# A change to a kernel

A Trainium2 kernel in Tile. Each change is traced through the code before it is run; then its result is given, and at the end why.

## The inputs

From the reference program:

~~~python
kernel_name = 'mk_decoder_preln_d2_seqx_r4_bdb4b0'
~~~

The reference program's inputs, by name, type and shape:

~~~text
x: float32 [32, 128, 256]
ctx_1024: float32 [32, 128, 256]
L0_attn_Wq: float32 [256, 256]
L0_attn_bq: float32 [256]
L0_attn_Wk: float32 [256, 256]
L0_attn_bk: float32 [256]
L0_attn_Wv: float32 [256, 256]
L0_attn_bv: float32 [256]
L0_xattn_W_Q: float32 [16, 256, 16]
L0_xattn_W_K: float32 [16, 256, 16]
L0_xattn_W_V: float32 [16, 256, 16]
L0_xattn_g_w: float32 [256, 256]
L0_xattn_g_b: float32 [256]
L0_xattn_out_w: float32 [256, 256]
L0_xattn_out_b: float32 [256]
L0_ffn_Wg: float32 [256, 8]
L0_ffn_W1: float32 [8, 256, 512]
L0_ffn_W2: float32 [8, 256, 512]
L0_ffn_W3: float32 [8, 512, 256]
L1_attn_omega_proj_w: float32 [2016, 256]
L1_attn_omega_proj_b: float32 [2016]
L1_attn_omega_out_w: float32 [256, 64]
L1_attn_omega_out_b: float32 [256]
L1_attn_vq_proj_in_w: float32 [64, 256]
L1_attn_vq_proj_in_b: float32 [64]
L1_attn_vq_proj_out_w: float32 [256, 64]
L1_attn_vq_proj_out_b: float32 [256]
L1_attn_codebook: float32 [64, 64]
L1_attn_omega_mix: float32 []
L1_attn_vq_mix: float32 []
L1_attn_norm_w: float32 [256]
L1_xattn_Wq: float32 [256, 256]
L1_xattn_bq: float32 [256]
L1_xattn_Wk: float32 [256, 16]
L1_xattn_bk: float32 [16]
L1_xattn_Wv: float32 [256, 16]
L1_xattn_bv: float32 [16]
L1_ffn_routing_W: float32 [8, 256]
L1_ffn_expert_bias: float32 [8]
L1_ffn_sW1: float32 [256, 128]
L1_ffn_sb1: float32 [128]
L1_ffn_sW2: float32 [128, 256]
L1_ffn_sb2: float32 [256]
L1_ffn_rW1: float32 [8, 256, 128]
L1_ffn_rb1: float32 [8, 128]
L1_ffn_rW2: float32 [8, 128, 256]
L1_ffn_rb2: float32 [8, 256]
~~~

## The kernel

This version passes the check below. Parts that the changes do not touch are left out, as marked.

~~~python
from contextlib import ExitStack
import concourse.bass as bass
from concourse import mybir
from concourse._compat import with_exitstack
from concourse.masks import make_identity
F32 = mybir.dt.float32
I32 = mybir.dt.int32
AF = mybir.ActivationFunctionType
ALU = mybir.AluOpType
AX = mybir.AxisListType
P = 128
B = 32
D = 256
NC = D // P
GB = 4
NG = B // GB
GT = GB * P
H = 16
HD = 16
E = 8
FF0 = 512
NF0 = FF0 // P
OM = 64
NBLK = 2 * B + E - 1
NX = 2 * NC * FF0 + NF0 * D
NREG = 12
REGION = (B + 1) * P
W = D + 2
# ... lines 29 to 41 left out
class K:
    def __init__(self, ctx, tc, ins, out):
        self.ctx, self.tc, self.nc, self.ins, self.out = ctx, tc, tc.nc, ins, out
        nc = self.nc
        self.const = const = ctx.enter_context(tc.tile_pool(name="const", bufs=1))
        self.ps = ctx.enter_context(
            tc.tile_pool(name="ps", bufs=4, space=bass.MemoryType.PSUM)
        )
        self.lnp = ctx.enter_context(tc.tile_pool(name="ln", bufs=2))
        self.n = 0
        self.x = [const.tile([P, GB, D], F32, name=f"x{g}", tag=f"x{g}") for g in range(NG)]
        self.load_x(0)
        self.rows = self.load("rows", [1, N_ROWS1])
        self.cols = self.load("cols", [P, N_COLS])
        self.ident = const.tile([P, P], F32, name="ident", tag="ident")
        make_identity(nc, self.ident)
        self.ones = const.tile([1, P], F32, name="ones", tag="ones")
# ... lines 59 to 65 stand in the diff
        ]
        self.vp = [
            const.tile([P, GB, 2 * HD], F32, name=f"vp{g}", tag=f"vp{g}") for g in range(NG)
# ... lines 69 to 72 left out
    def load(self, name, shape):
        t = self.const.tile(shape, F32, name=f"w_{name}", tag=f"w_{name}")
        self.nc.sync.dma_start(out=t, in_=self.ins[name])
        return t
    def load_x(self, g):
        src = self.ins["x"].rearrange("b p d -> p b d")
        self.nc.sync.dma_start(out=self.x[g], in_=src[:, g * GB : (g + 1) * GB, :])
    def load_rest(self):
# ... lines 81 to 87 stand in the diff
        self.wE = self.load("wE", [P, NC, 2 * D])
        self.wr1 = self.load("wr1", [P, NC, E])
        self.rw1 = self.load("rw1", [P, E, NC, P])
# ... lines 91 to 97 stand in the diff
        o, n = ROWS[name]
        if o < N_ROWS1:
            return self.rows[0:1, o : o + n]
# ... lines 101 to 107 left out
    def bank(self, shape, tag="m"):
        self.n += 1
        return self.ps.tile(shape, F32, name=f"ps{self.n}", tag=tag)
# ... lines 111 to 114 left out
    def project(self, out, xT, w, i, bias=None):
        for c in range(NC):
            self.nc.tensor.matmul(
                out, lhsT=xT[:, c, i * P : (i + 1) * P], rhs=w(c),
                start=c == 0, stop=c == NC - 1 and bias is None,
            )
        if bias is not None:
            self.bias_mm(out, bias)
    def stats(self, g):
        nc = self.nc
        x = self.x[g]
        st = self.lnp.tile([P, GB, 6], F32, name="ln_st")
        mv = self.lnp.tile([P, GB, 2], F32, name="ln_mv")
        ve = self.lnp.tile([P, GB], F32, name="ln_ve")
        rs = self.lnp.tile([P, GB], F32, name="ln_rs")
        for i in range(GB):
            nc.vector.bn_stats(st[:, i, :], x[:, i, :])
            nc.vector.bn_aggr(mv[:, i, :], st[:, i, :])
# ... lines 133 to 138 stand in the diff
            inst = self.nc.vector.tensor_scalar(
                h[:, i, 0:D], self.x[g][:, i, :], mv[:, i, 0:1], rs[:, i : i + 1], ALU.subtract, ALU.mult
            ).ins
            self.order(inst, behind)
        return h
    def order(self, inst, behind):
        if behind is not None:
            self.tc.add_manual_dep(
                inst, behind.name,
                mybir.DependencyInfo(mybir.DependencyClass.NoSync, mybir.DependencyReason.DATA),
# ... lines 149 to 179 stand in the diff
        self.k, self.nc, self.name, self.p1, self.p2 = k, nc, name, p1, p2
        self.tri = self.tile([P, P], "tri")
        nc.sync.dma_start(out=self.tri, in_=k.ins["before"])
        consts = self.tile([P, E + NBLK + 2 * B + 1], "consts")
        nc.sync.dma_start(out=consts, in_=k.ins["cconst"])
        o = [0, E, E + NBLK, E + NBLK + B, E + NBLK + B + 1, E + NBLK + 2 * B + 1]
        self.region, self.blocks, self.starts, self.part, self.tok = (
            consts[:, a:b] for a, b in zip(o, o[1:])
        )
        self.ones = self.tile([P, P], "ones")
        nc.vector.memset(self.ones, 1.0)
        self.cum = self.tile([P, B + 1, E], "cum")
# ... lines 192 to 198 stand in the diff
        nc.vector.memset(empty[:, D:], -1.0)
        for e in range(E):
            to = self.xs[e * REGION : (e + 1) * REGION, :].rearrange("(n p) w -> p n w", p=P)
            nc.sync.dma_start(out=to, in_=empty.unsqueeze(1).to_broadcast([P, REGION // P, W]))
        self.ys = pd.tile([(NBLK + 2 * B) * P, D], F32, name=f"{name}_ys", tag=f"{name}_ys")
    def tile(self, shape, name, dtype=F32):
        return self.p1.tile(shape, dtype, name=f"{self.name}_{name}", tag=f"{self.name}_{name}")
    def work(self, shape, name, dtype=F32):
# ... lines 207 to 226 stand in the diff
        self.both = self.work([P, GB, E], "both")
        nc.vector.tensor_add(self.both, self.sel[0], self.sel[1])
        for i in range(GB):
            b = g * GB + i
            nc.vector.tensor_add(self.cum[:, b + 1, :], self.cum[:, b, :], self.both[:, i, :])
        return top
    def scatter(self, table, key, src, rows):
        inst = self.nc.gpsimd.indirect_dma_start(
            out=table, out_offset=bass.IndirectOffsetOnAxis(ap=rows, axis=0), in_=src, in_offset=None,
        ).ins
        key = f"{self.name}_{key}"
        self.k.tc.declare_no_dep(inst, group=key, reason="every row that is read is written once")
        self.k.tc.add_to_no_dep_group(key, inst)
        return inst
    def place(self, g, h):
        nc = self.nc
        pp = self.k.bank([P, GB, E])
        nc.tensor.matmul(pp, lhsT=self.tri, rhs=self.both, start=True, stop=False)
        nc.tensor.matmul(pp, lhsT=self.ones, rhs=self.cum[:, g * GB : (g + 1) * GB, :], start=False, stop=True)
        at = self.work([P, GB, E], "at")
        nc.vector.tensor_add(at, pp, self.region.unsqueeze(1).to_broadcast([P, GB, E]))
        m = self.work([P, GB, E], "m")
        self.rows = []
        for n in range(2):
            nc.vector.tensor_mul(m, self.sel[n], at)
            row = self.work([P, GB], f"row{n}")
            nc.vector.tensor_reduce(row, m, AX.X, ALU.add)
            rowi = self.work([P, GB], f"rowi{n}", I32)
            nc.vector.tensor_copy(rowi, row)
            self.rows.append(rowi)
    def store(self, h, i, behind=None):
# ... lines 258 to 263 stand in the diff
        nc.tensor.matmul(pn, lhsT=self.ones, rhs=self.cum[:, B, :], start=True, stop=True)
        count = self.tile([P, E], "count")
        nc.vector.tensor_copy(count, pn)
        need = self.tile([P, E, B], "need")
        nc.vector.tensor_tensor(
            need, count.unsqueeze(2).to_broadcast([P, E, B]),
            self.starts.unsqueeze(1).to_broadcast([P, E, B]), ALU.is_gt,
        )
        nb = self.tile([P, E], "nb")
# ... lines 273 to 277 left out
        M = E - 1
        over = lambda v: v.unsqueeze(1).to_broadcast([P, NBLK, M])
# ... lines 280 to 302 left out
    def load_regs(self, b0):
        why = "counts of tokens, held to the table's range by min and max on the chip"
        n = min(NREG, NBLK - b0)
        load = self.nc.values_load_multi_w_load_instructions
        _, es = load(
# ... lines 308 to 310 left out
        _, rs = load(
# ... lines 312 to 320 left out
    def address(self, j, xb):
        at = self.work([P, 1], "to")
# ... lines 323 to 325 left out
        to = self.work([P, 1], "toi", I32)
# ... lines 327 to 330 left out
    def collect(self, g, yg):
        n = GB * 2 * P
        src = self.ys[NBLK * P + g * n : NBLK * P + (g + 1) * n, :].rearrange("(i p n) d -> p i n d", p=P, n=2)
        self.nc.sync.dma_start(out=yg, in_=src)
# ... lines 335 to 341 stand in the diff
    def __init__(self, k, g, pool):
        self.k, self.g, self.pool = k, g, pool
        self.disp = k.disp
        self.stats = k.stats(g)
    def tile(self, shape, name, **kw):
        return self.pool.tile(shape, F32, name=f"{self.name}_{name}", **kw)
    def norm(self, behind=None):
        self.h = self.tile([P, GB, W], "h", bufs=2)
        self.k.normed(self.g, self.h, self.stats, behind)
# ... lines 351 to 366 stand in the diff
        gs = slice(g * GB, (g + 1) * GB)
# ... lines 368 to 421 stand in the diff
        for c in range(NC):
# ... lines 423 to 445 stand in the diff
        tc.tile_pool(name="a1", bufs=1) as p1,
        tc.tile_pool(name="a2", bufs=2) as p2,
    ):
        wA = p1.tile([P, NC, 3 * D], F32, name="a_w")
        nc.scalar.dma_start(out=wA, in_=k.ins["wA"])
        k.load_rest()
        later()
        for g in range(NG):
            h = k.layernorm(g)
            hT = k.transposed(p2.tile([P, NC, GT], F32, name="a_hT"), h)
            soft = {}
            for what, w0 in (("k", D), ("v", 2 * D)):
                e = p2.tile([P, NC, GB, P], F32, name=f"a_e{what}")
                rs = p2.tile([P, NC, GB], F32, name=f"a_rs{what}")
# ... lines 460 to 477 left out
            ek, rk = soft["k"]
            ev, rv = soft["v"]
            nc.vector.tensor_scalar_mul(rk, rk, 1.0 / 16.0)
            eq = p2.tile([P, GB, D], F32, name="a_eq")
# ... lines 482 to 497 left out
            for c in range(NC):
                pt = k.bank([P, GB, P])
# ... lines 500 to 508 left out
            for i2 in range(GB // 2):
                pt = k.bank([P, 2, D])
# ... lines 511 to 544 left out
def stage_b(k, p1):
    nc, tc = k.nc, k.tc
    PR = H // 2
    with (
        tc.tile_pool(name="b2", bufs=2) as p2,
        tc.tile_pool(name="b3", bufs=3) as p3,
        tc.tile_pool(name="c2", bufs=1) as pc,
    ):
        trig, decay, ob = k.trig, k.decay, k.ob
# ... lines 554 to 577 left out
            def norm(self, behind=None):
                self.h = k.normed(self.g, k.lnp.tile([P, GB, D], F32, name="h"), self.stats, behind)
            def turn(self):
                k.transposed(self.cT, self.c)
                k.transposed(self.hT, self.h)
# ... lines 583 to 601 left out
            def project(self):
                i = self.i
                pqk = k.bank([P, 2 * D])
                k.project(pqk[:, 0:D], self.group.hT, lambda c: k.wb("q", c), i)
                k.project(pqk[:, D : 2 * D], self.group.cT, lambda c: k.wb("k", c), i)
                pv = k.bank([P, D + HD])
                for c in range(NC):
                    nc.tensor.matmul(
                        pv, lhsT=self.group.cT[:, c, i * P : (i + 1) * P], rhs=k.wb("v", c),
                        start=c == 0, stop=False,
                    )
                k.bias_mm(pv[:, D : D + HD], "E_bv")
                ra = p2.tile([P, 2 * D], F32, name="b_ra")
                rb = p2.tile([P, 2 * D], F32, name="b_rb")
                nc.vector.tensor_mul(ra, pqk, cos)
                pairs = pqk.rearrange("p (m two) -> p m two", two=2)
                rb2 = rb.rearrange("p (m two) -> p m two", two=2)
                for u in range(2):
                    nc.vector.tensor_mul(rb2[:, :, u], pairs[:, :, 1 - u], sin2[:, :, u])
                self.qk = p2.tile([P, 2 * D], F32, name="b_qk")
                nc.gpsimd.tensor_tensor(self.qk, ra, rb, ALU.add)
                pairs = pv[:, 0:D].rearrange("p (m s d) -> p m s d", s=2, d=HD)
                for s in range(2):
                    nc.scalar.copy(self.v[:, s, :, s, :], pairs[:, :, s, :])
                nc.scalar.copy(k.vp[self.g][:, i, 0:HD], pv[:, D : D + HD])
            def turn(self):
                pt = k.bank([P, 2, NC, P])
                for s in range(2):
                    for c in range(NC):
                        o = s * D + c * P
                        nc.tensor.transpose(pt[:, s, c, :], self.qk[:, o : o + P], k.ident)
                self.qT = p2.tile([P, NC, P], F32, name="b_qT")
                nc.scalar.copy(self.qT, pt[:, 0])
                self.kT = p2.tile([P, NC, 2, P], F32, name="b_kT")
                for s in range(2):
                    nc.scalar.activation(
                        self.kT[:, :, s, :], pt[:, 1], AF.Copy, scale=k.col("parity", s)
                    )
# ... lines 640 to 667 left out
            def norm(self):
                pt = k.bank([P, D])
                for c in range(NC):
                    nc.tensor.transpose(pt[:, c * P : (c + 1) * P], self.rT[:, c, :], k.ident)
                self.ret = p3.tile([P, H, HD], F32, name="b_ret")
                nc.scalar.copy(self.ret, pt.rearrange("p (h d) -> p h d", d=HD))
                sq = p2.tile([P, H, HD], F32, name="b_sq")
                nc.scalar.activation(sq, self.ret, AF.Square)
                var = p2.tile([P, H], F32, name="b_var")
                nc.vector.tensor_reduce(var, sq, AX.X, ALU.add)
                nc.vector.tensor_scalar(var, var, 1.0 / HD, GN_EPS, ALU.mult, ALU.add)
                rs = p2.tile([P, H], F32, name="b_rs")
                k.rsqrt(rs, var, H)
                self.last = nc.gpsimd.tensor_tensor(
                    self.ret, self.ret, rs.unsqueeze(2).to_broadcast([P, H, HD]), ALU.mult
                ).ins
                xs = k.x[self.g][:, self.i, :]
                k.order(nc.gpsimd.tensor_tensor(xs, xs, ob, ALU.add).ins, self.last)
# ... lines 686 to 752 left out
def stage_c(k):
    nc, tc = k.nc, k.tc
    with (
        tc.tile_pool(name="c1", bufs=1) as p1,
        tc.tile_pool(name="c3", bufs=3) as p3,
    ):
# ... lines 759 to 765 left out
        class Block:
# ... lines 767 to 770 left out
            def turn(self):
                pt = k.bank([P, NC, P])
                for c in range(NC):
                    nc.tensor.transpose(pt[:, c, :], self.xb[:, c * P : (c + 1) * P], k.ident)
                self.xT = p3.tile([P, NC, P], F32, name="c_xT")
                nc.scalar.copy(self.xT, pt)
# ... lines 777 to 788 left out
            def turn_hidden(self):
# ... lines 790 to 792 left out
                self.hid = p3.tile([P, NF0, P], F32, name="c_hid", bufs=2)
                nc.vector.tensor_copy(self.hid, ph)
            def down(self):
                py = k.bank([P, D])
                for f in range(NF0):
                    nc.tensor.matmul(
                        py, lhsT=self.hid[:, f, :], rhs=weights(self.j, 2 * NC * FF0 + f * D, D),
# ... lines 800 to 804 left out
        with tc.manual_schedule(engines={mybir.EngineType.PE, mybir.EngineType.SP}):
# ... lines 806 to 810 left out
            for j in range(NBLK):
                this, nxt, far = (live.get(j + n) for n in range(3))
# ... lines 813 to 823 left out
    with tc.tile_pool(name="cy", bufs=2) as p2:
        for g in range(NG):
            d.collect(g, p2.tile([P, GB, 2, D], F32, name="c_yg"))
def stage_d(k, later):
    nc, tc = k.nc, k.tc
    NE = OM * OM
    with (
        tc.tile_pool(name="d1", bufs=1) as p1,
        ExitStack() as late,
    ):
# ... lines 834 to 845 left out
        with tc.tile_pool(name="dw", bufs=1) as pw:
# ... lines 847 to 883 left out
        p2 = late.enter_context(tc.tile_pool(name="d2", bufs=2))
        G = p1.tile([OM, B, OM], F32, name="d_G")
        NB = 8
        for b8 in range(B // NB):
# ... lines 888 to 899 left out
            nc.vector.tensor_add(
                G[:, bs, :], om[:, bs, :],
                k.ident[0:OM, 0:OM].unsqueeze(1).to_broadcast([OM, NB, OM]),
            )
            nc.vector.scalar_tensor_tensor(G[:, bs, :], m2, -0.5, G[:, bs, :], ALU.mult, ALU.add)
            nc.vector.scalar_tensor_tensor(G[:, bs, :], pc, 1.0 / 6.0, G[:, bs, :], ALU.mult, ALU.add)
        def normalized(v, n, name):
# ... lines 907 to 913 stand in the diff
            nc.vector.tensor_scalar_mul(vn, v, ss)
            return vn
        def flipped(v, n, name):
            pt = k.bank([OM, n])
            nc.tensor.transpose(pt, v, k.ident[0:n, 0:n])
            t = p1.tile([OM, n], F32, name=f"d_t{name}")
            nc.vector.tensor_copy(t, pt)
# ... lines 921 to 936 left out
        nc.vector.tensor_add(sc, sc, w["iota"])
# ... lines 938 to 949 left out
        add = p1.tile([OM, D], F32, name="d_add")
# ... lines 951 to 956 left out
        for g in range(NG):
            y = ys[g]
            pt = k.bank([OM, GB, P])
# ... lines 960 to 973 left out
            ss = p2.tile([P, GB], F32, name="d_ss")
            rs = p2.tile([P, GB], F32, name="d_rs")
            for i2 in range(GB // 2):
                pl = k.bank([P, 2, D], "s")
# ... lines 978 to 994 left out
def stage_e(k):
    nc, tc = k.nc, k.tc
    J = R = 4
    with (
        tc.tile_pool(name="e1", bufs=1) as p1,
        tc.tile_pool(name="e2", bufs=2) as p2,
        tc.tile_pool(name="f1", bufs=2) as pf,
    ):
        pads = []
        for i in range(2):
# ... lines 1005 to 1010 stand in the diff
                self.stats = k.stats(g)
# ... lines 1012 to 1020 stand in the diff
                    nc.tensor.matmul(
                        pq, lhsT=k.wE[:, c, j * P : (j + 1) * P], rhs=self.hT[:, c, :],
                        start=c == 0, stop=c == NC - 1,
                    )
                nc.scalar.activation(self.qT[:, j], pq, AF.Identity, bias=k.col("E_bq", j))
        class Seq:
# ... lines 1027 to 1029 left out
            def largest(self):
                ps = [k.bank([P, J, P], "s") for _ in range(R)]
                for j in range(J):
                    for r in range(R):
                        rows = slice(32 * r, 32 * r + HD)
# ... lines 1035 to 1042 left out
            def less(self):
                pm = k.bank([P, J, P])
                flat = self.pad.rearrange("p m d -> p (m d)")
                for j in range(J):
                    nc.tensor.transpose(pm[:, j, :], flat[:, j * P : (j + 1) * P], k.ident)
                self.qm = p2.tile([P, J, P], F32, name="e_qm")
                self.less_by = nc.vector.tensor_add(self.qm, pm, self.group.qT[:, :, self.i, :]).ins
            def scores(self):
                self.e = p2.tile([P, R, J, P], F32, name="e_e")
                for r in range(R):
# ... lines 1053 to 1059 stand in the diff
                    rows = slice(32 * c, 32 * c + 32)
                    nc.tensor.matmul(
                        po[rows], lhsT=k.vp[self.g][:, self.i, :], rhs=self.e[:, :, :, rows],
                        start=True, stop=True,
# ... lines 1064 to 1066 left out
            def back(self):
                pt = k.bank([P, 4, 4, 32])
# ... lines 1069 to 1074 left out
                nc.vector.reciprocal(rc, pt[:, :, :, HD])
                t = p2.tile([P, D], F32, name="e_t")
                self.last = nc.vector.tensor_mul(
                    t.rearrange("p (c q d) -> p q c d", c=4, q=4), pt[:, :, :, 0:HD],
                    rc.unsqueeze(3).to_broadcast([P, 4, 4, HD]),
                ).ins
                xs = k.x[self.g][:, self.i, :]
# ... lines 1082 to 1092 stand in the diff
                    seqs[b] = Seq(groups[b // GB], b % GB)
# ... lines 1094 to 1110 stand in the diff
                    this.scores()
                if before:
# ... lines 1113 to 1146 stand in the diff
        tc.tile_pool(name="f2", bufs=1) as p1,
        tc.tile_pool(name="f3", bufs=3) as p3,
    ):
        hot = p1.tile([E, NBLK], F32, name="f_hot")
        nc.vector.tensor_scalar(hot, d.be[0:E, :], d.part[0:E, :], None, ALU.is_equal)
        pb = k.bank([P, NBLK])
        nc.tensor.matmul(pb, lhsT=k.rb1, rhs=hot, start=True, stop=True)
        bias = p1.tile([P, NBLK], F32, name="f_bias")
        nc.vector.tensor_copy(bias, pb)
        class Block:
# ... lines 1157 to 1161 left out
            def turn(self):
                pt = k.bank([P, NC, P])
                for c in range(NC):
                    nc.tensor.transpose(pt[:, c, :], self.xb[:, c * P : (c + 1) * P], k.ident)
                self.xT = p3.tile([P, NC, P], F32, name="f_xT")
                nc.scalar.copy(self.xT, pt)
                self.to = d.address(self.j, self.xb)
            def up(self):
# ... lines 1170 to 1177 left out
            def turn_hidden(self):
                ph = k.bank([P, P], "s")
                nc.tensor.transpose(ph, self.u, k.ident)
                self.hid = p3.tile([P, P], F32, name="f_hb")
                nc.scalar.activation(self.hid, ph, AF.Silu, bias=bias[:, self.j : self.j + 1])
            def down(self):
                py = k.bank([P, D])
                nc.tensor.matmul(
                    py, lhsT=self.hid, rhs=k.rw2[:, self.at, :].rearrange("p n f -> p (n f)"),
                    start=True, stop=True,
                )
# ... lines 1189 to 1201 stand in the diff
    with tc.tile_pool(name="fy", bufs=4) as p2:
        for g in range(NG):
            d.collect(g, p2.tile([P, GB, 2, D], F32, name="f_yg"))
            store(k, g)
def store(k, g):
    to = k.out.rearrange("b p d -> p b d")
    k.nc.sync.dma_start(out=to[:, g * GB : (g + 1) * GB, :], in_=k.x[g])
def stages_abc(k):
    tc = k.tc
    with (
        tc.tile_pool(name="r1", bufs=1) as p1,
        tc.tile_pool(name="r2", bufs=2) as p2,
        tc.tile_pool(name="rd", bufs=1, space=bass.MemoryType.DRAM) as pd,
    ):
        with tc.tile_pool(name="b1", bufs=1) as pb:
# ... lines 1217 to 1222 left out
def stages_def(k):
    tc = k.tc
    k.load_late()
    with (
        tc.tile_pool(name="g1", bufs=1) as p1,
        tc.tile_pool(name="g2", bufs=2) as p2,
        tc.tile_pool(name="gd", bufs=1, space=bass.MemoryType.DRAM) as pd,
# ... lines 1230 to 1241 left out
def constants():
    import numpy as np
    L = P
    base = (np.arange(0, HD, 2) + 0.4 * HD) / (1.4 * HD)
    power = (np.arange(-(L // 2), L - L // 2) / 512.0)[:, None]
    scale = base[None, :] ** power
    half = HD // 2
    ang = np.arange(L)[:, None] * (1.0 / 10000.0 ** (np.arange(half) / half))[None, :]
    sin, cos = np.sin(ang), np.cos(ang)
    sign = np.array([-1.0, 1.0])
    trig = np.empty((L, 2, 2, H, half, 2))
    for n, s in enumerate((scale, 1.0 / scale)):
        trig[:, 0, n] = (cos * s)[:, None, :, None]
        trig[:, 1, n] = (sin * s)[:, None, :, None] * sign
    gammas = 1.0 - np.exp(np.linspace(np.log(1.0 / 32.0), np.log(1.0 / 512.0), H))
# ... lines 1257 to 1263 stand in the diff
    cconst = np.concatenate([np.arange(E) * REGION, np.arange(NBLK), np.arange(B) * P])
# ... lines 1265 to 1271 stand in the diff
    a = {n: np.asarray(v) for n, v in inputs.items()}
    def chunks(w):
        return w.reshape(NC, P, -1).transpose(1, 0, 2)
    heads = lambda w: w.transpose(1, 0, 2).reshape(D, H * HD)
    rep_w = np.zeros((D, 4, 2 * HD), np.float32)
    rep_w[:, :, :HD] = a["L1_xattn_Wk"][:, None, :]
    rep_b = np.zeros((4, 2 * HD), np.float32)
# ... lines 1279 to 1287 left out
    bu = np.zeros((OM, OM), np.float32)
    bu[up_r, up_c] = a["L1_attn_omega_proj_b"]
    rows = np.concatenate([
        a["L0_attn_bq"], a["L1_xattn_bv"], a["L1_attn_vq_proj_in_b"], a["L1_attn_vq_proj_out_b"],
    ])[None, :]
    cols = np.concatenate([
        a["L0_attn_bk"].reshape(NC, P).T, a["L0_attn_bv"].reshape(NC, P).T, rep_b.reshape(P, 1),
# ... lines 1295 to 1300 stand in the diff
        wA=chunks(np.concatenate([a["L0_attn_Wq"].T, a["L0_attn_Wk"].T, a["L0_attn_Wv"].T], axis=1)),
        wB=chunks(np.concatenate([
            heads(a["L0_xattn_W_Q"]), heads(a["L0_xattn_W_K"]), heads(a["L0_xattn_W_V"]), a["L1_xattn_Wv"],
            rep_w.reshape(D, P), a["L0_xattn_g_w"].T, a["L0_xattn_out_w"].T,
        ], axis=1)),
        outb=np.broadcast_to(a["L0_xattn_out_b"], (P, D)),
        wg0=chunks(a["L0_ffn_Wg"]),
        wx=np.concatenate([
# ... lines 1309 to 1315 left out
        ob=np.broadcast_to(a["L1_attn_omega_out_b"], (OM, D)),
        normw=np.broadcast_to(a["L1_attn_norm_w"], (P, D)),
        mix=np.broadcast_to(np.stack([a["L1_attn_omega_mix"], a["L1_attn_vq_mix"]]).reshape(1, 2), (P, 2)),
        wE=chunks(spread(a["L1_xattn_Wq"])),
        wr1=chunks(a["L1_ffn_routing_W"].T),
# ... lines 1321 to 1327 stand in the diff
    return {n: np.ascontiguousarray(v) for n, v in out.items()}
def kernel(**inputs):
    import concourse.bacc as _bacc
# ... lines 1331 to 1344 left out
~~~

## The check

Each version is built for the chip and then run in the instruction-level simulator with its race detector on. The run must end, and the outputs must be finite and agree with the reference within bounds. A version can fail by a data race, a semaphore race, a deadlock, NaN or inf, wrong values, a read of memory that it has not written, or a refusal by the build. The simulator fills memory that was never written with NaN and refuses most reads of bytes that still belong to an earlier tile. Tile gives a tile its slot at its first write; tiles of one tag take their slots in the order in which the code first writes them, while other ready work may be reordered; a deadlock over slots is found when the kernel is built.

## Change 1, to the kernel above

~~~diff
--- before.py
+++ after.py
@@ -59,7 +59,7 @@
         nc.vector.memset(self.ones, 1.0)
         self.mhalf = const.tile([P, GB * H], F32, name="mhalf", tag="mhalf")
         nc.vector.memset(self.mhalf, -0.5)
-        self.half = const.tile([P, GB * E], F32, name="half", tag="half")
+        self.half = const.tile([P, 2, GB], F32, name="half", tag="half")
         nc.vector.memset(self.half, 0.5)
         self.kp = [
             const.tile([P, GT], F32, name=f"kp{g}", tag=f"kp{g}") for g in range(NG)
@@ -81,7 +81,6 @@
         for g in range(1, NG):
             self.load_x(g)
         self.wg0 = self.load("wg0", [P, NC, E])
-        self.tri = self.load("tri", [P, E, E])
     def load_late(self):
         self.const = self.ctx.enter_context(self.tc.tile_pool(name="late", bufs=1))
         self.rows2 = self.load("rows2", [1, N_ROWS - N_ROWS1])
@@ -91,7 +90,7 @@
         self.rw2 = self.load("rw2", [P, E, D])
         self.sw1 = self.load("sw1", [P, NC, P])
         self.sw2 = self.load("sw2", [P, D])
-        self.rb2 = self.load("rb2", [E + 1, D])
+        self.rb2 = self.load("rb2", [P, D])
         self.rb1 = self.load("rb1", [E, P])
         self.eb = self.load("eb", [P, E])
     def row(self, name):
@@ -133,6 +132,20 @@
         nc.vector.tensor_scalar_add(ve, mv[:, :, 1], LN_EPS)
         self.rsqrt(rs, ve, GB)
         return mv, rs
+    def shift(self, stats):
+        mv, rs = stats
+        nb = self.lnp.tile([P, GB], F32, name="ln_nb")
+        self.nc.vector.scalar_tensor_tensor(nb, mv[:, :, 0], -1.0, rs, ALU.mult, ALU.mult)
+        return nb
+    def normed_act(self, g, h, stats, behind=None):
+        nb = self.shift(stats)
+        for i in range(GB):
+            inst = self.nc.scalar.activation(
+                h[:, i, 0:D], self.x[g][:, i, :], AF.Identity, bias=nb[:, i : i + 1],
+                scale=stats[1][:, i : i + 1],
+            ).ins
+            self.order(inst, behind)
+        return h
     def normed(self, g, h, stats, behind=None):
         mv, rs = stats
         for i in range(GB):
@@ -149,31 +162,18 @@
             )
     def layernorm(self, g, pool=None, name="h"):
         return self.normed(g, (pool or self.lnp).tile([P, GB, D], F32, name=name), self.stats(g))
-    def transposed(self, out, h):
+    def transposed(self, out, h, act=False):
         nc = self.nc
         for c in range(NC):
             pt = self.bank([P, GB, P])
             for i in range(GB):
                 nc.tensor.transpose(pt[:, i, :], h[:, i, c * P : (c + 1) * P], self.ident)
             to = out[:, c, :].rearrange("p (i t) -> p i t", i=GB)
-            if c == 0:
+            if c == 0 or act:
                 nc.scalar.copy(to, pt)
             else:
                 nc.vector.tensor_copy(to, pt)
         return out
-    def ranks(self, pool, v, behind=None):
-        nc = self.nc
-        by_e = v.unsqueeze(3).to_broadcast([P, GB, E, E])
-        by_j = v.unsqueeze(2).to_broadcast([P, GB, E, E])
-        gt = pool.tile([P, GB, E, E], F32, name="rk_gt", bufs=1)
-        eq = pool.tile([P, GB, E, E], F32, name="rk_eq", bufs=1)
-        rank = pool.tile([P, GB, E], F32, name="rk")
-        self.order(nc.vector.tensor_tensor(gt, by_j, by_e, ALU.is_gt).ins, behind)
-        self.order(nc.vector.tensor_tensor(eq, by_j, by_e, ALU.is_equal).ins, behind)
-        nc.vector.tensor_mul(eq, eq, self.tri.unsqueeze(1).to_broadcast([P, GB, E, E]))
-        nc.vector.tensor_add(gt, gt, eq)
-        nc.vector.tensor_reduce(rank, gt, AX.X, ALU.add)
-        return rank
 class Dispatch:
     def __init__(self, k, name, p1, p2, pd):
         nc = k.nc
@@ -192,7 +192,9 @@
         nc.vector.memset(self.cum[:, 0, :], 0.0)
         self.spare = self.tile([P, NBLK], "spare")
         nc.vector.tensor_scalar(self.spare, self.blocks, float(P), self.part, ALU.mult, ALU.add)
-        self.wt = [self.tile([P, B], f"wt{n}") for n in range(2)]
+        self.wt = self.tile([P, 2, B], "wt")
+        self.down = self.tile([P, E], "down")
+        nc.vector.tensor_scalar(self.down, self.blocks[:, 0:E], -1.0, float(E), ALU.mult, ALU.add)
         self.xs = pd.tile([E * REGION, W], F32, name=f"{name}_xs", tag=f"{name}_xs")
         empty = self.tile([P, W], "empty")
         nc.vector.memset(empty[:, 0:D], 0.0)
@@ -207,20 +209,27 @@
         return self.p2.tile(
             shape, dtype, name=f"{self.name}_{name}", tag=f"{self.name}_{name}", bufs=8 if name in ("to", "toi") else 2
         )
-    def choose(self, g, rank, v, h):
+    def choose(self, g, v, h, behind=None):
         nc = self.nc
-        self.sel, top = [], []
+        down = self.down.unsqueeze(1).to_broadcast([P, GB, E])
+        over = lambda t: t.unsqueeze(2).to_broadcast([P, GB, E])
+        self.sel = []
+        top = self.work([P, 2, GB], "top")
         m = self.work([P, GB, E], "m")
         for n in range(2):
+            self.k.order(nc.vector.tensor_reduce(top[:, n], v, AX.X, ALU.max).ins, behind)
+            nc.vector.tensor_tensor(m, v, over(top[:, n]), ALU.is_equal)
+            nc.vector.tensor_mul(m, m, down)
+            first = self.work([P, GB], f"first{n}")
+            nc.vector.tensor_reduce(first, m, AX.X, ALU.max)
             s = self.work([P, GB, E], f"sel{n}")
-            nc.vector.tensor_single_scalar(s, rank, float(n), ALU.is_equal)
-            nc.vector.tensor_mul(m, s, v)
-            t = self.work([P, GB], f"top{n}")
-            nc.vector.tensor_reduce(t, m, AX.X, ALU.add)
+            nc.vector.tensor_tensor(s, down, over(first), ALU.is_equal)
             self.sel.append(s)
-            top.append(t)
-        nc.vector.tensor_mul(m, self.sel[0], self.blocks[:, 0:E].unsqueeze(1).to_broadcast([P, GB, E]))
-        nc.vector.tensor_reduce(h[:, :, D], m, AX.X, ALU.add)
+            if n == 0:
+                nc.vector.tensor_scalar(h[:, :, D], first, -1.0, float(E), ALU.mult, ALU.add)
+                left = self.work([P, GB, E], "left")
+                nc.vector.scalar_tensor_tensor(left, s, -3e38, v, ALU.mult, ALU.add)
+                v = left
         nc.vector.scalar_tensor_tensor(
             h[:, :, D + 1], h[:, :, D], 0.0, self.tok[:, g * GB : (g + 1) * GB], ALU.mult, ALU.add
         )
@@ -258,6 +267,7 @@
         for rowi in self.rows:
             inst = self.scatter(self.xs, "xs", h[:, i, :], rowi[:, i : i + 1])
             self.k.order(inst, behind)
+        return inst
     def finish(self):
         nc = self.nc
         pn = self.k.bank([P, E])
@@ -335,7 +345,7 @@
         for i in range(GB):
             x = self.k.x[g][:, i, :]
             for n in range(2):
-                w = self.wt[n][:, g * GB + i : g * GB + i + 1]
+                w = self.wt[:, n, g * GB + i : g * GB + i + 1]
                 self.nc.vector.scalar_tensor_tensor(x, yg[:, i, n, :], w, x, ALU.mult, ALU.add)
 class Route:
     name = "c"
@@ -351,16 +361,16 @@
     def turn(self):
         self.hT = self.tile([P, NC, GT], "hT")
         self.k.transposed(self.hT, self.h)
-    def logits(self, w):
+    def logits(self, w, first=0, n=GB):
         k = self.k
-        pl = k.bank([P, GB, E])
-        for i in range(GB):
-            k.project(pl[:, i, :], self.hT, lambda c: w[:, c, :], i)
+        pl = k.bank([P, n, E])
+        for i in range(n):
+            k.project(pl[:, i, :], self.hT, lambda c: w[:, c, :], first + i)
         return pl
     def place(self):
         self.disp.place(self.g, self.h)
     def store(self, i, behind=None):
-        self.disp.store(self.h, i, behind)
+        return self.disp.store(self.h, i, behind)
 class RouteC(Route):
     def choose(self):
         k, nc, g, d = self.k, self.k.nc, self.g, self.disp
@@ -368,54 +378,63 @@
         pl = self.logits(k.wg0)
         lg = self.pool.tile([P, GB, E], F32, name="c_lg")
         nc.vector.tensor_copy(lg, pl)
-        top = d.choose(g, k.ranks(self.pool, lg), lg, self.h)
+        top = d.choose(g, lg, self.h)
         ex = self.pool.tile([P, GB], F32, name="c_ex")
-        nc.vector.tensor_sub(ex, top[1], top[0])
+        nc.vector.tensor_sub(ex, top[:, 1], top[:, 0])
         nc.scalar.activation(ex, ex, AF.Exp)
         p = self.pool.tile([P, GB], F32, name="c_p")
         nc.vector.tensor_scalar_add(p, ex, 1.0)
-        nc.vector.reciprocal(d.wt[0][:, gs], p)
-        nc.vector.tensor_mul(d.wt[1][:, gs], ex, d.wt[0][:, gs])
+        nc.vector.reciprocal(d.wt[:, 0, gs], p)
+        nc.vector.tensor_mul(d.wt[:, 1, gs], ex, d.wt[:, 0, gs])
 class RouteF(Route):
     name = "f"
+    def norm(self, behind=None):
+        self.h = self.tile([P, GB, W], "h", bufs=3)
+        self.k.normed_act(self.g, self.h, self.stats, behind)
     def turn(self):
-        self.hT = self.tile([P, NC, GT], f"hT{self.g}", bufs=1)
-        self.k.transposed(self.hT, self.h)
-    def choose(self):
-        k, nc, g, d = self.k, self.k.nc, self.g, self.disp
-        gs = slice(g * GB, (g + 1) * GB)
-        pl = self.logits(k.wr1)
-        lg = self.tile([P, GB, E], "lg")
-        nc.vector.tensor_add(lg, pl, k.eb.unsqueeze(1).to_broadcast([P, GB, E]))
-        ex = self.tile([P, GB, E], "ex")
-        nc.vector.scalar_tensor_tensor(ex, lg, -1.0, lg, ALU.mult, ALU.min)
+        self.hT = self.tile([P, NC, GT], f"hT{self.g % (NG - 1)}", bufs=1)
+        self.k.transposed(self.hT, self.h, act=True)
+        self.lg = self.tile([P, GB, E], "lg")
+    def choose(self, half):
+        k = self.k
+        n = GB // 2
+        pl = self.logits(k.wr1, half * n, n)
+        k.nc.vector.tensor_add(
+            self.lg[:, half * n : (half + 1) * n], pl, k.eb.unsqueeze(1).to_broadcast([P, n, E])
+        )
+    def rank(self, behind=None):
+        d = self.disp
+        self.top = d.choose(self.g, self.lg, self.h, behind)
+        self.sel = d.sel
+    def share(self, behind=None):
+        nc, k, g, lg = self.k.nc, self.k, self.g, self.top
+        ex = self.tile([P, 2, GB], "ex")
+        k.order(nc.vector.scalar_tensor_tensor(ex, lg, -1.0, lg, ALU.mult, ALU.min).ins, behind)
         nc.scalar.activation(ex, ex, AF.Exp)
-        z = self.tile([P, GB, E], "z")
+        z = self.tile([P, 2, GB], "z")
         nc.vector.tensor_scalar_add(z, ex, 2.0)
         nc.vector.reciprocal(z, z)
         nc.vector.tensor_mul(z, z, ex)
-        z2 = self.tile([P, GB, E], "z2")
+        z2 = self.tile([P, 2, GB], "z2")
         nc.vector.tensor_mul(z2, z, z)
-        s = self.tile([P, GB, E], "s")
+        s = self.tile([P, 2, GB], "s")
         nc.vector.tensor_scalar_mul(s, z2, 1.0 / 17.0)
         for n in range(7, 0, -1):
             nc.vector.scalar_tensor_tensor(s, s, 1.0 / (2 * n + 1), z2, ALU.add, ALU.mult)
         nc.vector.scalar_tensor_tensor(s, s, 1.0, z, ALU.add, ALU.mult)
-        nc.vector.tensor_scalar_max(lg, lg, 0.0)
-        nc.vector.scalar_tensor_tensor(s, s, 2.0, lg, ALU.mult, ALU.add)
-        self.act = self.tile([P, GB, E], "act")
-        nc.gpsimd.tensor_tensor(
-            self.act.rearrange("p i e -> p (i e)"), s.rearrange("p i e -> p (i e)"), k.half, ALU.pow
-        )
-    def rank(self, behind=None):
-        k, nc, g, d = self.k, self.k.nc, self.g, self.disp
-        rank = k.ranks(self.pool, self.act, behind)
-        top = d.choose(g, rank, self.act, self.h)
-        for n in range(2):
-            nc.vector.tensor_copy(d.wt[n][:, g * GB : (g + 1) * GB], top[n])
-        self.cf = self.tile([P, GB, E + 1], f"cf{g}", bufs=1)
-        nc.vector.memset(self.cf[:, :, E:], 1.0)
-        nc.vector.scalar_tensor_tensor(self.cf[:, :, 0:E], rank, 2.0, self.act, ALU.is_lt, ALU.mult)
+        nc.vector.tensor_scalar_max(z, lg, 0.0)
+        nc.vector.scalar_tensor_tensor(s, s, 2.0, z, ALU.mult, ALU.add)
+        self.s = s
+    def root(self, behind=None):
+        nc, k, g, d = self.k.nc, self.k, self.g, self.disp
+        wt = d.wt[:, :, g * GB : (g + 1) * GB]
+        k.order(nc.gpsimd.tensor_tensor(wt, self.s, k.half, ALU.pow).ins, behind)
+        self.cf = cf = k.cf[:, g]
+        m = self.tile([P, GB, E], "m")
+        over = lambda n: wt[:, n].unsqueeze(2).to_broadcast([P, GB, E])
+        nc.gpsimd.tensor_tensor(cf[:, :, 0:E], self.sel[0], over(0), ALU.mult)
+        nc.gpsimd.tensor_tensor(m, self.sel[1], over(1), ALU.mult)
+        nc.gpsimd.tensor_tensor(cf[:, :, 0:E], cf[:, :, 0:E], m, ALU.add)
     def hidden(self):
         k, nc = self.k, self.k.nc
         ph = k.bank([P, GT], "s")
@@ -423,23 +442,28 @@
             nc.tensor.matmul(ph, lhsT=k.sw1[:, c, :], rhs=self.hT[:, c, :], start=c == 0, stop=c == NC - 1)
         self.hid = self.tile([P, GT], "hid")
         nc.scalar.activation(self.hid, ph, AF.Silu, bias=k.col("F_sb1"))
-        pt = k.bank([E + 1, GB, P])
-        for i in range(GB):
-            nc.tensor.transpose(pt[:, i, :], self.cf[:, i, :], k.ident)
-        self.cfT = self.tile([E + 1, GB, P], "cfT", bufs=1)
+    def turn_shares(self):
+        k, nc = self.k, self.k.nc
+        pt = k.bank([P, P])
+        nc.tensor.transpose(pt, self.cf.rearrange("p i e -> p (i e)"), k.ident)
+        self.cfT = self.tile([P, P], "cfT")
         nc.scalar.copy(self.cfT, pt)
     def shared(self):
         k, nc = self.k, self.k.nc
-        for i2 in range(GB // 2):
-            py = k.bank([P, 2, D])
-            for u in range(2):
-                i = 2 * i2 + u
-                nc.tensor.matmul(
-                    py[:, u, :], lhsT=self.hid[:, i * P : (i + 1) * P], rhs=k.sw2, start=True, stop=False
-                )
-                nc.tensor.matmul(py[:, u, :], lhsT=self.cfT[:, i, :], rhs=k.rb2, start=False, stop=True)
-            xs = k.x[self.g][:, 2 * i2 : 2 * i2 + 2, :]
-            nc.vector.tensor_add(xs, py, xs)
+        py = [k.bank([P, 2, D]) for _ in range(2)]
+        for i in range(GB):
+            rows = slice(32 * i, 32 * i + E + 1)
+            nc.tensor.matmul(
+                py[i % 2][:, i // 2, :], lhsT=self.cfT[rows, :], rhs=k.rb2[rows, :], start=True, stop=False
+            )
+        for i in range(GB):
+            nc.tensor.matmul(
+                py[i % 2][:, i // 2, :], lhsT=self.hid[:, i * P : (i + 1) * P], rhs=k.sw2,
+                start=False, stop=True,
+            )
+        for u in range(2):
+            xs = k.x[self.g][:, u::2, :]
+            nc.vector.tensor_add(xs, py[u], xs)
 def stage_a(k, later):
     nc, tc = k.nc, k.tc
     with (
@@ -907,7 +931,7 @@
             sq = p1.tile([n, OM], F32, name=f"d_sq{name}")
             ss = p1.tile([n, 1], F32, name=f"d_ss{name}")
             nc.scalar.activation(sq, v, AF.Square, accum_out=ss)
-            nc.gpsimd.tensor_tensor(ss, ss, k.half[0:n, 0:1], ALU.pow)
+            nc.gpsimd.tensor_tensor(ss, ss, k.half[0:n, 0, 0:1], ALU.pow)
             nc.vector.tensor_scalar_max(ss, ss, NORM_EPS)
             nc.vector.reciprocal(ss, ss)
             vn = p1.tile([n, OM], F32, name=f"d_vn{name}")
@@ -1005,6 +1029,9 @@
             t = p1.tile([P, H, 2 * HD], F32, name=f"e_pad{i}")
             nc.gpsimd.memset(t, 0.0)
             pads.append(t)
+        k.cf = p1.tile([P, NG, GB, 32], F32, name="f_cf")
+        nc.gpsimd.memset(k.cf, 0.0)
+        nc.gpsimd.memset(k.cf[:, :, :, E : E + 1], 1.0)
         class Group:
             def __init__(self, g):
                 self.g = g
@@ -1012,9 +1039,9 @@
                 self.hT = p2.tile([P, NC, GT], F32, name="e_hT")
                 self.qT = p2.tile([P, J, GB, P], F32, name="e_qT")
             def norm(self, behind=None):
-                self.h = k.normed(self.g, k.lnp.tile([P, GB, D], F32, name="h"), self.stats, behind)
+                self.h = k.normed_act(self.g, k.lnp.tile([P, GB, D], F32, name="h"), self.stats, behind)
             def turn(self):
-                k.transposed(self.hT, self.h)
+                k.transposed(self.hT, self.h, act=True)
             def queries(self, j):
                 pq = k.bank([P, GB, P])
                 for c in range(NC):
@@ -1053,7 +1080,7 @@
                     rows = slice(32 * r, 32 * r + HD + 1)
                     ps = k.bank([P, J, P], "s")
                     nc.tensor.matmul(ps, lhsT=self.keys[rows, :], rhs=self.qm[rows], start=True, stop=True)
-                    nc.scalar.activation(self.e[:, r], ps, AF.Exp, scale=1.0 / 16.0)
+                    self.exp_by = nc.scalar.activation(self.e[:, r], ps, AF.Exp, scale=1.0 / 16.0).ins
             def values(self):
                 po = k.bank([P, R, J, 32])
                 for c in range(4):
@@ -1082,11 +1109,12 @@
                 self.summed = nc.gpsimd.tensor_tensor(xs, xs, t, ALU.add).ins
         with tc.manual_schedule(engines={mybir.EngineType.PE}):
             groups = {0: Group(0), 1: Group(1)}
-            groups[0].norm()
-            groups[1].norm()
+            for g in range(2):
+                groups[g].norm()
             groups[0].turn()
             for j in range(J):
                 groups[0].queries(j)
+            groups[1].turn()
             seqs, routes = {}, {}
             def seq(b):
                 if 0 <= b < B and b not in seqs:
@@ -1094,17 +1122,26 @@
                 return seqs.get(b)
             seq(0).largest()
             seq(0).less()
-            for b in range(B + 12):
+            for b in range(B + 1):
                 g, i = divmod(b, GB)
                 before, this, nxt = seq(b - 1), seq(b), seq(b + 1)
+                def route(n):
+                    lag, rest = divmod(b - n, GB)
+                    return routes[lag] if rest == 0 and lag in routes else None
                 if nxt:
                     nxt.largest()
                 if g + 1 < NG:
-                    if i == 0:
-                        groups[g + 1].turn()
-                    else:
-                        for j in ((0, 1), (2, 3), ())[i - 1]:
-                            groups[g + 1].queries(j)
+                    for j in ((0, 1), (2,), (3,), ())[i]:
+                        groups[g + 1].queries(j)
+                if i == 3 and g + 2 < NG:
+                    groups[g + 2].turn()
+                for n, half in ((9, 0), (10, 1)):
+                    if r := route(n):
+                        r.choose(half)
+                if r := route(7):
+                    r.turn()
+                if r := route(12):
+                    r.place()
                 if before:
                     before.values()
                 if this:
@@ -1113,34 +1150,67 @@
                     before.back()
                 if nxt:
                     nxt.less()
-                last = before.last if before else None
-                if i == 1 and g + 2 < NG:
+                if b >= 5 and i == 1:
+                    routes[g - 1] = RouteF(k, g - 1, pf)
+                if i == 0 and g + 2 < NG:
                     groups[g + 2] = Group(g + 2)
                 if i == 2 and g + 2 < NG:
-                    groups[g + 2].norm(last)
-                for n, what in enumerate(("start", "norm", "turn", "choose", "rank", "place")):
-                    lag, rest = divmod(b - 5 - n, GB)
-                    if rest == 0 and 0 <= lag < NG:
-                        if what == "start":
-                            routes[lag] = RouteF(k, lag, pf)
-                        elif what == "norm":
-                            routes[lag].norm(last)
-                        elif what == "rank":
-                            routes[lag].rank(nxt.less_by if nxt else None)
-                            if lag == NG - 1:
-                                k.disp.finish()
-                        else:
-                            getattr(routes[lag], what)()
-                lag, rest = divmod(b - 10, GB)
-                if 0 <= lag < NG - 1:
-                    routes[lag].store(rest, before.summed if before else None)
-                lag = b - B - 1
-                if 0 <= lag < NG:
-                    routes[lag].hidden()
-                if 0 <= lag - 1 < NG:
-                    routes[lag - 1].shared()
+                    groups[g + 2].norm(this.exp_by)
+                if r := route(6):
+                    r.norm(this.exp_by if this else None)
+                less_by = nxt.less_by if nxt else None
+                if r := route(11):
+                    r.rank(less_by)
+                if r := route(12):
+                    r.share(less_by)
+                lag, rest = divmod(b - 13, GB)
+                if lag in routes:
+                    last = routes[lag].store(rest, before.summed)
+                    if rest == 0:
+                        routes[lag].root(last)
+            r6, r7 = routes[NG - 2], RouteF(k, NG - 1, pf)
+            routes[NG - 1] = r7
+            r = [routes[g] for g in range(NG)]
             for rest in range(GB):
-                routes[NG - 1].store(rest)
+                last = r[NG - 3].store(rest)
+            r[NG - 3].root(last)
+            r[0].hidden()
+            r[0].turn_shares()
+            r6.choose(0)
+            r6.choose(1)
+            r6.rank()
+            r7.norm()
+            r[0].shared()
+            r6.place()
+            r[1].hidden()
+            r[1].turn_shares()
+            r7.turn()
+            r[1].shared()
+            for rest in range(GB):
+                last = r6.store(rest)
+            r[2].hidden()
+            r7.choose(0)
+            r7.choose(1)
+            r7.rank()
+            r[2].turn_shares()
+            r[2].shared()
+            r[3].hidden()
+            r[3].turn_shares()
+            r7.place()
+            for rest in range(GB):
+                last = r7.store(rest)
+            k.disp.finish()
+            r[3].shared()
+            r6.share()
+            r7.share()
+            r6.root(last)
+            r7.root(last)
+            for g in range(4, NG):
+                r[g].hidden()
+                if g > 4:
+                    r[g - 1].shared()
+                r[g].turn_shares()
+            r[NG - 1].shared()
 def stage_f(k):
     nc, tc, d = k.nc, k.tc, k.disp
     with (
@@ -1189,13 +1259,13 @@
                 yb = p3.tile([P, D], F32, name="f_yb", bufs=8)
                 nc.vector.tensor_copy(yb, py)
                 d.send(self.j, self.to, yb)
-        AHEAD = 8
+        AHEAD = 9
         with tc.manual_schedule(engines={mybir.EngineType.PE, mybir.EngineType.SP}):
             live = {j: Block(j) for j in range(AHEAD)}
-            for j in range(-3, NBLK):
+            for j in range(-4, NBLK):
                 if 0 <= j and j + AHEAD < NBLK:
                     live[j + AHEAD] = Block(j + AHEAD)
-                for n, what in ((3, "turn"), (2, "up"), (1, "turn_hidden"), (0, "down")):
+                for n, what in ((4, "turn"), (3, "up"), (1, "turn_hidden"), (0, "down")):
                     if 0 <= j + n < NBLK:
                         getattr(live[j + n], what)()
                 live.pop(j, None)
@@ -1257,7 +1327,6 @@
     dist = np.arange(L)[None, :] - np.arange(L)[:, None]
     decay = np.where(dist >= 0, gammas[:, None, None] ** np.maximum(dist, 0), 0.0)
     decay = decay.reshape(NC, 4, 2, L, L).transpose(3, 1, 0, 2, 4).reshape(L, 4, 4, L)
-    tri = np.broadcast_to(np.tri(E, k=-1), (P, E, E))
     iota = np.broadcast_to(np.arange(OM), (B, OM))
     before = np.triu(np.ones((P, P)), k=1)
     part = np.arange(P)[:, None]
@@ -1265,7 +1334,7 @@
     cconst = np.concatenate([
         np.broadcast_to(cconst, (P, cconst.size)), part, NBLK * P + 2 * (np.arange(B) * P + part),
     ], axis=1)
-    out = dict(before=before, cconst=cconst, trig=trig.reshape(L, 2, 2 * D), decay=decay, tri=tri, iota=iota)
+    out = dict(before=before, cconst=cconst, trig=trig.reshape(L, 2, 2 * D), decay=decay, iota=iota)
     return {n: np.ascontiguousarray(a, np.float32) for n, a in out.items()}
 def layout(inputs):
     import numpy as np
@@ -1295,6 +1364,9 @@
         a["L1_ffn_sb1"].reshape(P, 1), spread(a["L1_xattn_bq"]).reshape(4, P).T,
         a["L0_xattn_g_b"].reshape(NC, P).T, (np.arange(P)[:, None] // HD % 2 == np.arange(2)).astype(np.float32),
     ], axis=1)
+    rb2 = np.zeros((GB, 32, D), np.float32)
+    rb2[:, 0:E] = a["L1_ffn_rb2"]
+    rb2[:, E] = a["L1_ffn_sb2"]
     w12 = np.stack([a["L0_ffn_W1"], a["L0_ffn_W2"]], axis=1)
     out = dict(
         x=a["x"], ctx=a["ctx_1024"], rows=rows[:, :N_ROWS1], rows2=rows[:, N_ROWS1:], cols=cols,
@@ -1321,7 +1393,7 @@
         rw1=a["L1_ffn_rW1"].reshape(E, NC, P, P).transpose(2, 0, 1, 3),
         rw2=a["L1_ffn_rW2"].transpose(1, 0, 2),
         sw1=chunks(a["L1_ffn_sW1"]), sw2=a["L1_ffn_sW2"],
-        rb2=np.concatenate([a["L1_ffn_rb2"], a["L1_ffn_sb2"][None, :]]), rb1=a["L1_ffn_rb1"],
+        rb2=rb2.reshape(P, D), rb1=a["L1_ffn_rb1"],
         eb=np.broadcast_to(a["L1_ffn_expert_bias"], (P, E)),
     )
     out.update(constants())
~~~

### Trace

1. Hunks in order.
 - `half`: [P,32] becomes [P,2,GB].
 - `tri` is dropped and `rb2` becomes [P,D].
 - `shift` and `normed_act` are added (tag `ln_nb`); `transposed` gains `act`; `ranks` is removed.
 - Dispatch: `wt` becomes [P,2,B], `down` is new, `choose` is rewritten, `store` returns its instruction.
 - `logits` handles halves.
 - RouteF: `h` has bufs=3, `hT` is taken modulo 7, and there are new `choose`, `rank`, `share`, `root`, `turn_shares` and `shared`.
 - Stage D's `half` slice; `k.cf` is 4096 bytes per partition; Group norm and turn move to ScalarE; `exp_by` is new.
 - The stage E loop and its tail are rescheduled; stage F has `AHEAD = 9` and lags 4, 3, 1, 0.
 - Host: `tri` is gone and `rb2` is laid out as 4 x 32 rows.

2. Is `normed_act` legal? It computes `rs*x + nb` with `nb = -mean*rs`, both [P,1] SBUF operands. ScalarE takes these as scale and bias, so the values match `normed`. Tags `ln_mv` and `ln_rs` have two slots. At b=4g Group(g+2) writes one, at 4g+1 RouteF(g-1) writes the other, and both norms read at 4g+2. The next writer is at 4g+4. Two slots suffice.

3. Group timing. `groups[1].turn()` precedes b=0, where `groups[1].queries(0)` and `(1)` run; j=2 is at i=1 and j=3 at i=2. `nxt.less()` for sequence 4g+4 comes at b=4g+3, after all four. `groups[g+2].turn()` at i=3 reads the `h` normed at i=2. Group g+2's `qT` is first written at b=4g+4, while group g's last `less` was at 4g+2. This closes.

4. `choose`: the maximum, equality, then `m*down` with `down = 8-e`. Its maximum selects the lowest tied e, and `first` equals `8-e`. `s` marks that expert, and `-3e38` removes it for the second trip. Selecting before the softplus and square root preserves order, since both increase. `h[:, :, D] = 8 - first` is the expert number. Sound.

5. RouteF lags. Created 4g+5, norm 4g+6, turn 4g+7, halves 4g+9 and 4g+10, rank 4g+11, place and share 4g+12, stores 4g+13 to 4g+16, root 4g+13. `hT0` is reused by r7 only after `r[0].hidden()` in PE order. `sel` has two slots; after the loop r6 and r7 hold both until their roots. These fit.

6. Which row indices does `store` use? `Dispatch.store` iterates `for rowi in self.rows`, and `Dispatch.place` begins afresh with `self.rows = []`. The rows belong to the Dispatch, not to the route. Take b=16:
 - `route(12)` gives divmod(4,4) = (1,0), so `routes[1].place()` runs in the first half of the trip and replaces `self.rows` with group 1's rows.
 - At the trip's end divmod(3,4) = (0,3), so `routes[0].store(3, ...)` scatters group 0's `h[:, 3, :]` through group 1's `rowi[:, 3:4]`.

 In the old loop, place for g ran at 4g+10, stores ran 4g+10 to 4g+13, and the next place ran at 4g+14, so nothing overlapped. In the new loop place(g+1) is at 4g+16, the same trip as store(g,3) and earlier in it.

7. How far does this go? It repeats at b=20, 24, 28 and 32, the last with lag 4 after `routes[5].place()`. The rows of group 0, i=3 are never scattered and keep the empty fill with token -1. Groups 0 to 3 land their i=3 tokens in the regions of the next group's experts. At b=32 group 4's i=3 tokens go to group 5's rows, and after the loop `r[NG - 3].store(3)` writes those same rows again. The no-dep group's reason, "every row that is read is written once", no longer holds, and two writes of the same rows by DMAs on one queue are not ordered by issue. Whichever write lands last, 128 tokens with two places each vanish from `xs`.

8. What reads the lost places? `collect` loads all of `self.ys[NBLK * P + ...]`, two rows per token. The printed lines show `ys` only as `pd.tile(...)`, with no fill. Rows are written by `send` at addresses computed from the token column of `xb`. A token absent from `xs` cannot have its rows sent, so `collect` meets unwritten `ys` rows. On a chip the product with `wt` then enters `k.x` and the output. The lines of `address` are left out, but with fewer valid rows than destinations some destination must stay empty.

9. `shared`: each `py` is [P,2,D] fp32, 2*256*4 = 2048 bytes, exactly one bank. The starts are: i=0 on `py[0][:,0]`, i=1 on `py[1][:,0]`, i=2 on `py[0][:,1]`, i=3 on `py[1][:,1]`. Only then come the `start=False` matmuls. The Trainium skill's PSUM page states that a first matmul clears the written bits of the whole 2 KiB bank over its quadrants. So i=2's start clears the bits of i=0's columns, and the later `hid @ sw2` for i=0 overwrites the `cfT @ rb2` term. The same happens to i=1 through i=3. i=2 and i=3 survive. On a chip half of each group's tokens lose the bias term: finite but wrong values. The old loop closed each group before opening the next in that bank.

10. Row tiles of the same `shared`: partitions 32*i of `cfT` and `rb2` agree at 0, 32, 64 and 96. The i=0 and i=2 matmuls come from different row tiles into one bank, with i=1 between them in the other bank. The Trainium skill leaves ordering of such row tiles to software, so a conflict is possible but not certain.

11. Remaining places. `k.cf` is memset whole before column E is set to 1.0, so no transposed column is unwritten. `rb2` rows 32i..32i+8 hold rb2 and sb2. `root`'s GpSimd operands are all in SBUF. Stage D's `k.half[0:n, 0, 0:1]` is [n,1]. The stage F lags read only what earlier trips made.

12. Weighing. Two faults are certain on any schedule: the replaced `self.rows` (step 6) and the cleared written bits (step 9). The second alone would give finite errors on a chip. The first leaves `ys` rows unwritten, which the simulator fills with NaN and `collect` reads. A reported race on the doubly written `xs` rows, or plain wrong values if those DRAM bytes hold old finite data, is less likely. The forecast is that NaN turns up.

Verdict before the run: it produces NaN or inf (chance of passing: 3 in 100).

### Result

The version failed with a data race.

~~~text
PsumBankConflict: PSUM bank conflict (core 0): PE WRITE(ps1406_13400) and the earlier PE WRITE(ps1406_13400) both use PSUM bank 0, partitions 0-31, and nothing orders them: the earlier instruction is PE instruction #5134 and engine PE is only synchronized with PE instructions through #5129. PSUM collision: two Tensor Engine matmuls from different row tiles (stationary operands at SBUF partitions 0 and 64, tiling mode 32x128) write the same PSUM bank quadrant (partitions 0-127 and 0-127) without ordering. The PE array runs different row tiles of one tiling mode concurrently; on trn2 this is NRT error 1004 (PSUM_COLLISION) at 4 or more fp32 columns per matmul and silently wrong sums at 1-2 columns.
Prior Instruction I-13402 :  PE Matmult wait:S[Activation_49]>=1089 out=[dt.float32@ps1406_13400_set:[[512, 128], [1, 256]]] in=[dt.float32@w_rb2_9000_set:[[256, 9], [1, 256]], dt.float32@f_cfT_13353_set:[[128, 9], [1, 128]]] start_tensor_calc=True stop_tensor_calc=False tile_size=(32, 128) tile_position=(0, 0) 
Current Instruction I-13404 :  PE Matmult out=[dt.float32@ps1406_13400_set+256:[[512, 128], [1, 256]]] in=[dt.float32@w_rb2_9000_set+16384:[[256, 9], [1, 256]], dt.float32@f_cfT_13353_set+8192:[[128, 9], [1, 128]]] start_tensor_calc=True stop_tensor_calc=False tile_size=(32, 128) tile_position=(64, 0) 
~~~

## Trying a fix

Step 10 found it: `shared` i=0 and i=2, SBUF partitions 0 and 64, mode 32x128, write ps1406 at +0 and +256, instructions I-13402 and I-13404. One bank per i also cures step 9; placing after the store cures step 6.

~~~diff
--- before.py
+++ after.py
@@ -451,18 +451,18 @@
     def shared(self):
         k, nc = self.k, self.k.nc
-        py = [k.bank([P, 2, D]) for _ in range(2)]
+        py = [k.bank([P, D]) for _ in range(GB)]
         for i in range(GB):
             rows = slice(32 * i, 32 * i + E + 1)
             nc.tensor.matmul(
-                py[i % 2][:, i // 2, :], lhsT=self.cfT[rows, :], rhs=k.rb2[rows, :], start=True, stop=False
+                py[i], lhsT=self.cfT[rows, :], rhs=k.rb2[rows, :], start=True, stop=False
             )
         for i in range(GB):
             nc.tensor.matmul(
-                py[i % 2][:, i // 2, :], lhsT=self.hid[:, i * P : (i + 1) * P], rhs=k.sw2,
+                py[i], lhsT=self.hid[:, i * P : (i + 1) * P], rhs=k.sw2,
                 start=False, stop=True,
             )
-        for u in range(2):
-            xs = k.x[self.g][:, u::2, :]
-            nc.vector.tensor_add(xs, py[u], xs)
+        for i in range(GB):
+            xs = k.x[self.g][:, i, :]
+            nc.vector.tensor_add(xs, py[i], xs)
 def stage_a(k, later):
     nc, tc = k.nc, k.tc
@@ -1141,6 +1141,4 @@
                 if r := route(7):
                     r.turn()
-                if r := route(12):
-                    r.place()
                 if before:
                     before.values()
@@ -1169,4 +1167,6 @@
                     if rest == 0:
                         routes[lag].root(last)
+                if r := route(12):
+                    r.place()
             r6, r7 = routes[NG - 2], RouteF(k, NG - 1, pf)
             routes[NG - 1] = r7
~~~

Each row tile now has its own bank and one accumulation group, so neither collision nor cleared bits remain. The four banks fill all four slots of tag "m"; earlier tiles there are drained without help from later PE work. Placing after the trip's store keeps each group's rows until its last store, and `place` still precedes the next trip's first store. The main risk is another fault hidden behind the race, perhaps in left-out lines. Chance of passing: 70 in 100.

The patched version passed the check.

The run confirms that the patched version passes; it was not run on a chip. One bank per i cures the collision and keeps the row-tiled bias term. The bank separation and the move of `place` were not tested alone, so steps 6 and 9 are argued from code. The patch gives up the paired adds, making four where two stood, holds all four "m" banks, and puts `place` later in the trip.

## Why change 1 failed

The rule is on the Trainium skill's PSUM page: different row tiles may not access one bank at once, and software must order them. Queue order on TensorE is not enough, and the columns being disjoint does not help.

On a chip the two could collide and end the run with error 1004.

The kernel before the change used `cfT[:, i, :]` from partition 0 every time, a single row tile.

The trace in hindsight. Step 10 found the pair and then let it go: "so a conflict is possible but not certain". It noted the i=1 matmul between them, but that matmul orders nothing. Tile gives these two TensorE writes, from different row tiles to one bank of one tile, queue order only, so the race detector had to object.

Step 12 omitted step 10 from its ranking and put the NaN from step 6 first, although `shared` for `r[0]` runs in stage E, before stage F's `collect`.

Step 8's "must stay empty" leans on `address`, which is mostly left out, and no run showed the NaN.

Step 6 is sound: `self.rows` was shared, and b=16 places group 1 before group 0's last store.

Step 9's cleared bits follow from the PSUM page; their effect was not seen in a run.

To carry over. When small-K matmuls are moved to operands at partitions 0, 32, 64 and 96, list the PSUM bank of each row tile: two row tiles of one tiling mode that write one bank quadrant with nothing but queue order between them can collide, even at disjoint columns.
